# A change to a kernel

A Trainium2 kernel in raw Bass. Each change is traced through the code before it is run; then its result is given, and at the end why.

## The inputs

From the reference program:

~~~python
kernel_name = 'mk_decoder_postln_d1_seqx_r4_c392f3'
~~~

The reference program's inputs, by name, type and shape:

~~~text
x: float32 [2, 512, 1024]
ctx_4096: float32 [2, 1024, 1024]
L0_attn_Wq: float32 [1024, 1024]
L0_attn_Wk: float32 [1024, 1024]
L0_attn_Wv: float32 [1024, 1024]
L0_attn_Wo: float32 [1024, 1024]
L0_xattn_x1_scale: float32 [1]
L0_xattn_x1_zp: float32 [1]
L0_xattn_x2_scale: float32 [1]
L0_xattn_x2_zp: float32 [1]
L0_ffn_g_codes: int32 [2752, 1024]
L0_ffn_g_absmax: float32 [2752, 16]
L0_ffn_g_lora_a: float32 [1024, 16]
L0_ffn_g_lora_b: float32 [16, 2752]
L0_ffn_u_codes: int32 [2752, 1024]
L0_ffn_u_absmax: float32 [2752, 16]
L0_ffn_u_lora_a: float32 [1024, 16]
L0_ffn_u_lora_b: float32 [16, 2752]
L0_ffn_d_codes: int32 [1024, 2752]
L0_ffn_d_absmax: float32 [1024, 43]
L0_ffn_d_lora_a: float32 [2752, 16]
L0_ffn_d_lora_b: float32 [16, 1024]
~~~

## The kernel

This version passes the check below. Parts that the changes do not touch are left out, as marked.

~~~python
from contextlib import ExitStack
import numpy as np
import concourse.bass as bass
from concourse import mybir
ALU = mybir.AluOpType
ACT = mybir.ActivationFunctionType
AX_X = mybir.AxisListType.X
F32 = mybir.dt.float32
# ... lines 9 to 14 stand in the diff
TOK = B * S
TT = TOK // P
ST = S // P
KT = D // P
HEADS = 16
HD = D // HEADS
PAIRS = HEADS // 2
DFF = 2752
FT = -(-DFF // P)
FP = FT // 2
QB = 64
R = 16
NSRC = 1024
SLOTS = 4
EPS = 1e-5
MASKED = -1e30
ROUND = 1.5 * 2.0 ** 23
QMID = 128.0
NF4 = [-1.0, -0.6961928009986877, -0.5250730514526367, -0.39491748809814453, -0.28444138169288635,
# ... lines 34 to 40 stand in the diff
    hi = ctx.enter_context(nc.sbuf_tensor(f"{name}_hi", [P, SLOTS, BANK], F32R))
    lo = ctx.enter_context(nc.sbuf_tensor(f"{name}_lo", [P, SLOTS, BANK], F32R))
    return raw, hi, lo
def three_products(nc, out, a_hi, a_lo, b_hi, b_lo, start, stop):
    nc.tensor.matmul(out, a_hi, b_hi, start=start, stop=False)
    nc.tensor.matmul(out, a_hi, b_lo, start=False, stop=False)
    return nc.tensor.matmul(out, a_lo, b_hi, start=False, stop=stop)
def qkv_phase(nc, act_hi, act_lo, qkv, xT, w_qkv):
    NPASS = 3 * D // BANK
    with ExitStack() as ctx:
        x_raw = ctx.enter_context(nc.sbuf_tensor("x_raw", [P, 2, TOK], F32))
        w_raw, w_hi, w_lo = weight_split_slots(ctx, nc, "w_qkv")
        acc = ctx.enter_context(nc.psum_tensor("qkv_acc", [P, TT, BANK], F32))
        sem = lambda n: ctx.enter_context(nc.semaphore(n))
# ... lines 55 to 58 left out
        w_hi_done = sem("w_hi_done")
        w_lo_done = sem("w_lo_done")
# ... lines 61 to 66 left out
        def _(sp):
            for kt in range(KT):
                if kt >= 2:
                    sp.wait_ge(x_lo_done, kt - 1)
                sp.dma_start(x_raw[:, kt % 2, :], xT[kt]).then_inc(x_landed[kt % 2], 16)
        @block.gpsimd
        def _(pool):
            with pool.Fori(0, NPASS) as n:
                for kt in range(KT):
                    pool.wait_ge(w_lo_done, n * KT + (kt + 1))
                    pool.dma_start(w_raw[:, kt % SLOTS, :], w_qkv[bass.ds(n * KT + kt, 1)].rearrange("a p n -> p (a n)")
                                   ).then_inc(w_landed[kt % SLOTS], 16)
        def split_hi(act, n, kt):
            act.wait_ge(w_landed[kt % SLOTS], n * 32 + 16 * (kt // SLOTS + 1))
            act.wait_ge(w_used, n * KT + (kt + 1))
            nc.scalar.activation(w_hi[:, kt % SLOTS, :], w_raw[:, kt % SLOTS, :], ACT.Copy).then_inc(w_hi_done, 1)
        def split_lo(dve, n, kt):
            dve.wait_ge(w_hi_done, n * KT + (kt + 1))
            nc.vector.tensor_tensor(w_lo[:, kt % SLOTS, :], w_raw[:, kt % SLOTS, :],
                                    w_hi[:, kt % SLOTS, :].bitcast(F32), ALU.subtract).then_inc(w_lo_done, 1)
        @block.scalar
        def _(act):
            for kt in range(KT):
                act.wait_ge(x_landed[kt % 2], 16 * (kt // 2 + 1))
                nc.scalar.activation(act_hi[:, kt, :], x_raw[:, kt % 2, :], ACT.Copy).then_inc(x_hi_done, 1)
                if kt < SLOTS:
                    split_hi(act, 0, kt)
            def turn(n, last):
                for kt in range(SLOTS, KT):
                    split_hi(act, n, kt)
                if not last:
                    for kt in range(SLOTS):
                        split_hi(act, n + 1, kt)
                for t in range(0, TT, 2):
                    act.wait_ge(acc_done, n * TT + (t + 1))
                    nc.scalar.activation(qkv[:, t, bass.ds(n * BANK, BANK)], acc[:, t, :], ACT.Copy
                                         ).then_inc(even_out, 1)
# ... lines 104 to 107 left out
        def _(dve):
            dve.sem_inc(w_lo_done, SLOTS)
            for kt in range(KT):
                dve.wait_ge(x_hi_done, kt + 1)
                nc.vector.tensor_tensor(act_lo[:, kt, :], x_raw[:, kt % 2, :], act_hi[:, kt, :].bitcast(F32),
                                        ALU.subtract).then_inc(x_lo_done, 1)
                if kt < SLOTS:
                    split_lo(dve, 0, kt)
            def turn(n, last):
                for kt in range(SLOTS, KT):
                    split_lo(dve, n, kt)
                if not last:
                    for kt in range(SLOTS):
                        split_lo(dve, n + 1, kt)
                for t in range(1, TT, 2):
                    dve.wait_ge(acc_done, n * TT + (t + 1))
                    nc.vector.tensor_copy(qkv[:, t, bass.ds(n * BANK, BANK)], acc[:, t, :]).then_inc(odd_out, 1)
# ... lines 125 to 128 left out
        def _(pe):
            pe.sem_inc(w_used, SLOTS)
            pe.sem_inc(even_out, TT // 2)
            pe.sem_inc(odd_out, TT // 2)
            with pe.Fori(0, NPASS) as n:
                for kt in range(KT):
                    pe.wait_ge(x_lo_done, kt + 1)
                    pe.wait_ge(w_lo_done, n * KT + (kt + 1 + SLOTS))
# ... lines 137 to 144 left out
                    if kt == KT - 1:
                        last.then_inc(acc_done, 1)
                        pe.wait_ge(acc_done, n * TT + TT)
                        pe.sem_inc(w_used, 1)
                    else:
                        last.then_inc(w_used, 1)
def attention_phase(nc, act_hi, act_lo, qkv, ident, ident_r, mask_r, rope):
    UB = 2 + 8 * (PAIRS - 1) + 6
    CR = 2
    with ExitStack() as ctx:
        sb = lambda n, s, d=F32: ctx.enter_context(nc.sbuf_tensor(n, s, d))
        ps = lambda n, s: ctx.enter_context(nc.psum_tensor(n, s, F32))
        sem = lambda n: ctx.enter_context(nc.semaphore(n))
# ... lines 158 to 193 left out
        scale = float(HD) ** -0.5
        LAST = PAIRS - 1
# ... lines 196 to 199 left out
        def tile_units(b, hp, i):
            first = b * UB + 2 + hp * 8
# ... lines 202 to 220 left out
        def _(sp):
# ... lines 222 to 226 left out
        def _(pool):
# ... lines 228 to 230 left out
            def rotate(b, hp):
                for m in range(2):
                    it2 = (b * PAIRS + hp) * 2 + m
                    src = raw(m, b, hp)
# ... lines 235 to 249 left out
        def _(pe):
# ... lines 251 to 272 left out
            def turn_probs(b, hp, i):
                pe.wait_ge(diag_done, step(b, hp, i) + 1 + CR)
                first, units = tile_units(b, hp, i)
# ... lines 276 to 283 left out
            def values(b, hp, i):
                first, units = tile_units(b, hp, i)
# ... lines 286 to 289 left out
                for j in range(i + 1):
                    flat = lambda pt: pt[:, i % 2, j].rearrange("p h q -> p (h q)")
# ... lines 292 to 320 left out
        def _(act):
# ... lines 322 to 327 left out
            def exps(b, hp, i):
# ... lines 329 to 334 left out
                for h in range(2):
                    last = nc.scalar.activation(prob[:, i % 2, h, 0:n], score[:, i % 2, h, 0:n], ACT.Exp,
                                                bias=neg_max[:, i % 2, h:h + 1], scale=scale,
# ... lines 338 to 385 left out
        def _(dve):
# ... lines 387 to 417 left out
            def out_lo(b, hp):
                dve.wait_ge(out_hi_done, b * PAIRS + hp + 1 + CR)
                for h in range(2):
                    r = slice(h * HD, (h + 1) * HD)
                    part = lambda a: a[r, bass.ds(hp, 1), bass.ds(b * S, S)].rearrange("p a (t q) -> p a t q", t=ST)
                    last = nc.vector.tensor_tensor(part(act_lo), out_ps[r, :, h:h + 1].rearrange("p t a q -> p a t q"),
# ... lines 424 to 459 left out
        self.eng, self.sem, self.count = eng, sem, 0
# ... lines 461 to 464 left out
def row_stats(nc, dve, x, stats, mv):
    done = dve.chain
# ... lines 467 to 471 left out
        last = nc.vector.bn_aggr(mv[:, t], stats[:, t])
    done(last)
def inverse_root(nc, dve, mv, rstd, var_ready, root_done):
    done = dve.chain
# ... lines 476 to 485 left out
        self.eng, self.chain = eng, Chain(eng, sem)
def norm_tensors(ctx, nc, name):
    sb = lambda n, s: ctx.enter_context(nc.sbuf_tensor(f"{name}_{n}", s, F32))
    sem = lambda n: ctx.enter_context(nc.semaphore(f"{name}_{n}"))
    return (sb("stats", [P, TT, 2, 6]), sb("mv", [P, TT, 2]), sb("rstd", [P, 4, TT]),
            sem("chain"), sem("var_ready"), sem("root_done"))
# ... lines 492 to 496 left out
def output_phase(nc, act_hi, act_lo, x1, ctx_q, x, w_o, ctx_dram, scales, qc):
    NPASS = D // BANK
    NC = B * KT
    with ExitStack() as ctx:
# ... lines 501 to 503 left out
        stats, mv, rstd, chain, var_ready, root_done = norm_tensors(ctx, nc, "ln1")
        sem = lambda n: ctx.enter_context(nc.semaphore(n))
# ... lines 506 to 512 left out
        w_hi_done = sem("o_w_hi_done")
        w_lo_done = sem("o_w_lo_done")
# ... lines 515 to 520 left out
        def _(sp):
# ... lines 522 to 527 left out
        def _(pool):
# ... lines 529 to 548 left out
        def _(act):
# ... lines 550 to 556 left out
        def _(dve):
# ... lines 558 to 562 left out
            def split(u):
                dve.wait_ge(w_hi_done, u + 1)
                nc.vector.tensor_tensor(w_lo[:, u % SLOTS, :], w_raw[:, u % SLOTS, :],
                                        w_hi[:, u % SLOTS, :].bitcast(F32), ALU.subtract).then_inc(w_lo_done, 1)
# ... lines 567 to 584 left out
        def _(pe):
            for n in range(NPASS):
                for kt in range(KT):
                    u = n * KT + kt
                    pe.wait_ge(w_lo_done, u + 1)
# ... lines 590 to 597 left out
                    if kt == KT - 1:
                        pe.wait_ge(acc_done, (n + 1) * TT)
                        pe.sem_inc(w_used, 1)
                    else:
                        last.then_inc(w_used, 1)
def cross_phase(nc, x1, ctx_q, qc, ident, ident_b):
    with ExitStack() as ctx:
        sb = lambda n, s, d=F32: ctx.enter_context(nc.sbuf_tensor(n, s, d))
        sem = lambda n: ctx.enter_context(nc.semaphore(n))
# ... lines 607 to 614 left out
        stats, mv, rstd, chain, var_ready, root_done = norm_tensors(ctx, nc, "ln2")
# ... lines 616 to 639 left out
        def _(pool):
            nc.gpsimd.memset(ones[:], 1.0).then_inc(ones_set, 1)
        @block.tensor
        def _(pe):
# ... lines 644 to 662 left out
        def _(act):
            for t in range(TT):
                act.wait_ge(q_turned, t + 1)
                nc.scalar.activation(q1T[:, :, t * P:(t + 1) * P], turned[:, t % 2], ACT.Copy).then_inc(q_copied, 1)
            root_on_scalar(nc, act, rstd, var_ready, root_done)
        @block.vector
        def _(dve):
            v = Vec(dve, chain)
            for b in range(B):
                dve.wait_ge(col_done, b + 1)
                nc.vector.tensor_scalar(col_term[:, b], acc[:, b], qc[:, 6:7], None, ALU.mult).then_inc(col_out, 1)
# ... lines 674 to 686 left out
            def finish(t):
# ... lines 688 to 693 left out
                v.chain(nc.vector.scalar_tensor_tensor(out=x1[:, t], in0=y, scalar=qc[:, 8:9], in1=x1[:, t],
                                                       op0=ALU.mult, op1=ALU.add))
# ... lines 696 to 702 left out
            finish(TT - 1)
            row_stats(nc, v, x1, stats, mv)
            inverse_root(nc, v, mv, rstd, var_ready, root_done)
# ... lines 706 to 725 stand in the diff
        hi_done = sem("x_hi_copied")
        lo_done = sem("x_lo_copied")
        t_done = sem("t_done")
        t_low_done = sem("t_low_done")
        t_sum_done = sem("t_sum_done")
        t_hi_done = sem("t_hi_done")
        block = ctx.enter_context(nc.Block())
# ... lines 733 to 739 stand in the diff
                if t >= 2:
                    pe.wait_ge(lo_done, t - 1)
                for kt in range(KT):
                    last = nc.tensor.transpose(turned[:, t % 2, kt], x2[:, t, kt * P:(kt + 1) * P], ident[:])
                last.then_inc(turned_done, 1)
            pe.wait_ge(lo_done, TT)
            pe.wait_ge(a_lo_done, 1)
            for n in range(2):
                c = slice(n * BANK, (n + 1) * BANK)
                for kt in range(KT):
                    both = dict(out=t_ps[:, c], lhsT=a_split[:, kt], rhs=act_hi[:, kt, c])
                    if kt == 0:
                        nc.tensor.matmul(**both, start=True, stop=False)
                    nc.tensor.matmul(t_ps[0:R2, c], a_split[:, kt, 0:R2], act_lo[:, kt, c], start=False,
                                     stop=False, skip_group_check=True)
                    if kt:
                        last = nc.tensor.matmul(**both, start=False, stop=kt == KT - 1)
            last.then_inc(t_done, 1)
        @block.scalar
# ... lines 759 to 766 stand in the diff
            act.wait_ge(t_done, 1)
            nc.scalar.activation(t_low[:], t_ps[R2:2 * R2, :], ACT.Copy).then_inc(t_low_done, 1)
            act.wait_ge(t_sum_done, 1)
            for g in range(2):
# ... lines 771 to 780 stand in the diff
                nc.vector.tensor_tensor(act_lo[:, :, c], turned[:, t % 2], act_hi[:, :, c].bitcast(F32), ALU.subtract
                                        ).then_inc(lo_done, 1)
            dve.wait_ge(t_low_done, 1)
# ... lines 784 to 814 stand in the diff
        code_landed = [sem(f"code_landed{i}") for i in range(2)]
        scale_landed = [sem(f"scale_landed{i}") for i in range(2)]
# ... lines 817 to 824 stand in the diff
        w_ready = sem("w_ready")
        w_hi_done = sem("f_w_hi_done")
        w_lo_done = sem("f_w_lo_done")
        zero_set = sem("zero_set")
        ad_ready = sem("ad_ready")
        pool_passed = sem("pool_passed")
        g_done = sem("g_done")
# ... lines 832 to 888 stand in the diff
                    pool.sem_inc(pool_passed, 1)
                    nc.gpsimd.tensor_copy(b_split[:, e], b_raw[:, e]).then_inc(b_hi_done, 1)
                    pool.wait_ge(b_hi_done, p * 2 + (e + 1))
                    low = slice(2 * R, 4 * R)
                    nc.gpsimd.tensor_tensor(b_split[low, e], b_raw[low, e], b_split[low, e].bitcast(F32),
# ... lines 894 to 1081 stand in the diff
        y_added = sem("l_y_added")
        out_ready = sem("out_ready")
        stored = sem("stored")
        block = ctx.enter_context(nc.Block())
        @block.sync
        def _(sp):
            sp.dma_start(b_raw[:], lora_b).then_inc(b_landed, 16)
            for t in range(TT):
                sp.wait_ge(out_ready, t + 1)
                sp.dma_start(out[t * P:(t + 1) * P, :], y[:, t]).then_inc(stored, 16)
# ... lines 1092 to 1104 stand in the diff
                    pe.wait_ge(y_added, t - 1)
                for n in range(2):
                    c = slice(n * BANK, (n + 1) * BANK)
                    last = nc.tensor.matmul(y_ps[:, t % 2, c], td[:, t * P:(t + 1) * P], b_split[:, c],
                                            start=True, stop=True)
                last.then_inc(y_done, 1)
        @block.vector
        def _(dve):
# ... lines 1113 to 1119 stand in the diff
            for t in range(TT):
                dve.wait_ge(y_done, t + 1)
                nc.vector.tensor_tensor(y[:, t], y[:, t], y_ps[:, t % 2], ALU.add).then_inc(y_added, 1)
            dve.wait_ge(y_added, TT)
# ... lines 1124 to 1127 left out
def constants_phase(nc, ident, ident_b, ident_r, mask_r):
    with nc.semaphore("const_step") as step, nc.sbuf_tensor("mask", [P, P], F32) as mask, nc.Block() as block:
        @block.gpsimd
        def _(pool):
            nc.gpsimd.memset(ident[:], 0.0).then_inc(step, 1)
# ... lines 1133 to 1142 left out
def program(nc, xT, x, w_qkv, w_o, ctx_dram, rope, s1, z1, s2, z2, codes, scales, gu_lora_a, gu_lora_b, d_lora_a,
            d_lora_b, out):
    with ExitStack() as ctx:
        sb = lambda n, s, d=F32: ctx.enter_context(nc.sbuf_tensor(n, s, d))
        act_hi = sb("act_hi", [P, KT, TOK], F32R)
        act_lo = sb("act_lo", [P, KT, TOK], F32R)
        ident = sb("ident", [P, P])
        ident_b = sb("ident_b", [P, P], BF16)
        with nc.sbuf_tensor("ident_r", [P, P], F32R) as ident_r, nc.sbuf_tensor("mask_r", [P, P], F32R) as mask_r:
            constants_phase(nc, ident, ident_b, ident_r, mask_r)
            with nc.sbuf_tensor("qkv", [P, TT, 3 * D], F32) as qkv:
                qkv_phase(nc, act_hi, act_lo, qkv, xT, w_qkv)
                attention_phase(nc, act_hi, act_lo, qkv, ident, ident_r, mask_r, rope)
        x1 = sb("x1", [P, TT, D])
        with nc.sbuf_tensor("ctx_q", [P, B * KT, NSRC], BF16) as ctx_q, nc.sbuf_tensor("qc", [P, 16], F32) as qc:
# ... lines 1158 to 1168 stand in the diff
    cs = np.stack([np.cos(ang), np.sin(ang)]).astype(np.float32)
    cs = np.repeat(cs, 2, axis=2)
    return cs.reshape(2, ST, P, HD).transpose(2, 0, 1, 3)
def kernel(**inputs):
    import concourse.bacc as _bacc
    from concourse.bass_utils import run_bass_kernel_spmd as _run
    g = {k: np.asarray(v) for k, v in inputs.items()}
    f = {k[7:]: v for k, v in g.items() if k.startswith("L0_ffn_")}
    pad = FT * P - DFF
    x = g["x"].reshape(TOK, D)
# ... lines 1179 to 1189 left out
    codes = pairs([up_codes(f["g_codes"]), up_codes(f["u_codes"]),
# ... lines 1191 to 1193 left out
    scales = np.stack([pairs([gs[b], us[b], d_scales[b]]) for b in range(2)])
# ... lines 1195 to 1198 left out
    arrays = {
        "in_xT": x.T.reshape(KT, P, TOK),
        "in_x": x,
        "in_w_qkv": np.concatenate([tiles(g["L0_attn_W" + c]) for c in "qkv"]),
        "in_w_o": tiles(g["L0_attn_Wo"]),
        "in_ctx": g["ctx_4096"].reshape(B * KT, P, NSRC),
        "in_rope": rope_table(),
        "in_s1": g["L0_xattn_x1_scale"], "in_z1": g["L0_xattn_x1_zp"],
        "in_s2": g["L0_xattn_x2_scale"], "in_z2": g["L0_xattn_x2_zp"],
        "in_codes": codes,
# ... lines 1209 to 1215 stand in the diff
    nc = _bacc.Bacc("TRN2", target_bir_lowering=False, num_devices=1)
    args = [nc.dram_tensor(k, v.shape, mybir.dt.from_np(v.dtype), kind="ExternalInput").ap() for k, v in arrays.items()]
    out = nc.dram_tensor("out", (TOK, D), F32, kind="ExternalOutput").ap()
    program(nc, *args, out)
    r = _run(nc, [arrays], core_ids=[0])
    return r.results[0]["out"].reshape(B, S, D)
~~~

## The check

Each version is built for the chip and then run in the instruction-level simulator with its race detector on. The run must end, and the outputs must be finite and agree with the reference within bounds. A version can fail by a data race, a semaphore race, a deadlock, NaN or inf, wrong values, a read of memory that it has not written, or a refusal by the build. The simulator fills memory that was never written with NaN and refuses most reads of bytes that still belong to an earlier tile. The race detector takes semaphore waits and drains, with what follows from them, as order. Queue order serves between TensorE's matmuls and transposes, except in the row-tile case below; on another engine it does not order a compute instruction's write after an earlier compute instruction's read, whatever the distance. It also counts as data races, when nothing orders them, two engines on one PSUM bank and 32-partition quadrant, reads included; two matmuls from different row tiles of one tiling mode into one bank and quadrant; and two Pool instructions in which different Q7 cores both read or both write the same 16 partitions, the cores being counted from each operand's start partition. A wait on an engine's compute instruction covers its earlier compute instructions. Most reads of SBUF or PSUM bytes last written under another tensor's name are refused, padding included.

## Change 1, to the kernel above

~~~diff
--- before.py
+++ after.py
@@ -9,6 +9,7 @@
 F32R = mybir.dt.float32r
 BF16 = mybir.dt.bfloat16
 I32 = mybir.dt.int32
+I16 = mybir.dt.int16
 P = 128
 BANK = 512
 B, S, D = 2, 512, 1024
@@ -34,7 +35,7 @@
        -0.18477343022823334, -0.09105003625154495, 0.0, 0.07958029955625534, 0.16093020141124725,
        0.2461123019456863, 0.33791524171829224, 0.44070982933044434, 0.5626170039176941,
        0.7229568362236023, 1.0]
-LADDER = [(k, -NF4[k] * 4.0 ** k) if k < 7 else (k, NF4[k] * 2.0 ** (5 - 2 * (k - 8))) for k in range(2, 16, 2)]
+LADDER = [(k, -NF4[k] * 4.0 ** k) if k < 7 else (k, NF4[k] * 2.0 ** (5 - 2 * (k - 8))) for k in (1, 3, 5, 8, 10, 12, 14)]
 NL = len(LADDER)
 def weight_split_slots(ctx, nc, name):
     raw = ctx.enter_context(nc.sbuf_tensor(f"{name}_raw", [P, SLOTS, BANK], F32))
@@ -706,20 +707,18 @@
             for t in range(TT):
                 last = normalize(nc, x1[:, t], x1[:, t], mv, rstd, t)
             v.chain(last)
-def turn_phase(nc, act_hi, act_lo, x2, ident, lora_t, ad, lora_a, d_lora_a):
+def turn_phase(nc, act_hi, act_lo, x2, ident, lora_t, lora_a):
     R2 = 2 * R
     with ExitStack() as ctx:
         sb = lambda n, s, d=F32: ctx.enter_context(nc.sbuf_tensor(n, s, d))
         sem = lambda n: ctx.enter_context(nc.semaphore(n))
         a_raw = sb("a_raw", [P, KT, R2])
         a_split = sb("a_split", [P, KT, 2 * R2], F32R)
-        ad_raw = sb("ad_raw", [P, FT, R])
         t_low = sb("t_low", [R2, TOK])
         t_sum = sb("t_sum", [R2, TOK])
         turned = ctx.enter_context(nc.psum_tensor("x_turned", [P, 2, KT, P], F32))
         t_ps = ctx.enter_context(nc.psum_tensor("t_ps", [2 * R2, TOK], F32))
         a_landed = sem("a_landed")
-        ad_landed = sem("ad_landed")
         a_hi_done = sem("a_hi_done")
         a_lo_done = sem("a_lo_done")
         turned_done = sem("x_turned_done")
@@ -733,7 +732,6 @@
         @block.sync
         def _(sp):
             sp.dma_start(a_raw[:], lora_a.rearrange("(k p) r -> p k r", p=P)).then_inc(a_landed, 16)
-            sp.dma_start(ad_raw[:], d_lora_a.rearrange("(k p) r -> p k r", p=P)).then_inc(ad_landed, 16)
         @block.tensor
         def _(pe):
             for t in range(TT):
@@ -759,8 +757,6 @@
         def _(act):
             act.wait_ge(a_landed, 16)
             nc.scalar.activation(a_split[:, :, 0:R2], a_raw[:], ACT.Copy).then_inc(a_hi_done, 1)
-            act.wait_ge(ad_landed, 16)
-            nc.scalar.activation(ad[:, :, 0:R], ad_raw[:], ACT.Copy).then_inc(a_hi_done, 1)
             for t in range(TT):
                 act.wait_ge(turned_done, t + 1)
                 nc.scalar.activation(act_hi[:, :, t * P:(t + 1) * P], turned[:, t % 2], ACT.Copy).then_inc(hi_done, 1)
@@ -771,10 +767,9 @@
                 nc.scalar.activation(lora_t[g * R2:(g + 1) * R2, :], t_sum[:], ACT.Copy).then_inc(t_hi_done, 1)
         @block.vector
         def _(dve):
-            dve.wait_ge(a_hi_done, 2)
+            dve.wait_ge(a_hi_done, 1)
             nc.vector.tensor_tensor(a_split[:, :, R2:2 * R2], a_raw[:], a_split[:, :, 0:R2].bitcast(F32),
                                     ALU.subtract).then_inc(a_lo_done, 1)
-            nc.vector.tensor_tensor(ad[:, :, R:2 * R], ad_raw[:], ad[:, :, 0:R].bitcast(F32), ALU.subtract)
             for t in range(TT):
                 dve.wait_ge(hi_done, t + 1)
                 c = slice(t * P, (t + 1) * P)
@@ -784,31 +779,30 @@
             nc.vector.tensor_tensor(t_sum[:], t_ps[0:R2, :], t_low[:], ALU.add).then_inc(t_sum_done, 1)
             dve.wait_ge(t_hi_done, 1)
             nc.vector.tensor_tensor(lora_t[2 * R2:3 * R2, :], t_sum[:], lora_t[0:R2, :].bitcast(F32), ALU.subtract)
-def ffn_phase(nc, act_hi, act_lo, y, td_ps, lora_t, ad, codes, scales, lora_b):
-    NU = 6
+def ffn_phase(nc, act_hi, act_lo, y, td_ps, lora_t, codes, scales, lora_b, d_lora_a):
     R6 = 6 * R
     W = D
+    ST2 = 2 * NL
+    C = 2
+    LAST = FP - 1
     with ExitStack() as ctx:
         sb = lambda n, s, d=F32: ctx.enter_context(nc.sbuf_tensor(n, s, d))
         ps = lambda n, s: ctx.enter_context(nc.psum_tensor(n, s, F32))
         sem = lambda n: ctx.enter_context(nc.semaphore(n))
         code = sb("code", [P, 2, W], I32)
-        pos = sb("pos", [P, W], I32)
-        term = sb("term", [P, 3, W])
-        value = sb("value", [P, W])
+        neg = sb("neg", [P, 2, W], I16)
+        pos = sb("pos", [P, 2, W], I16)
+        term = sb("term", [P, 2, 2, W])
+        value = sb("value", [P, 2, W])
         weight = sb("weight", [P, 2, W])
-        gu_hi = sb("gu_hi", [P, 2, KT, P], F32R)
-        gu_lo = sb("gu_lo", [P, 2, KT, P], F32R)
-        d_hi = sb("d_hi", [P, 2, D], F32R)
-        d_lo = sb("d_lo", [P, 2, D], F32R)
-        h = sb("h", [P, TOK])
-        h_hi = sb("h_hi", [P, 2, TOK], F32R)
-        h_lo = sb("h_lo", [P, 2, TOK], F32R)
+        gu_hi = sb("gu_hi", [P, 4, KT, P], F32R)
+        gu_lo = sb("gu_lo", [P, 4, KT, P], F32R)
+        d_w = sb("d_w", [P, 2, D])
+        h = sb("h", [P, 2, TOK])
         b_raw = sb("b_raw", [R6, 2, 2 * P])
         b_split = sb("b_split", [R6, 2, 2 * P], F32R)
-        ad_now = sb("ad_now", [P, 2, 2 * R], F32R)
-        zero = sb("ffn_zero", [P, 2 * R], F32R)
-        zero_f = sb("ffn_zero_f", [P, 2 * R])
+        ad_now = sb("ad_now", [P, 2, 2 * R])
+        zero = sb("ffn_zero", [P, TT * 2 * R])
         g_ps = ps("g_ps", [P, TOK])
         u_ps = ps("u_ps", [P, TOK])
         y_ps = ps("y_ps", [P, 2, BANK])
@@ -817,8 +811,7 @@
         b_landed = [sem(f"b_landed{i}") for i in range(2)]
         b_hi_done = sem("b_hi_done")
         b_ready = sem("b_ready")
-        pos_ready = sem("pos_ready")
-        neg_ready = sem("neg_ready")
+        ladders = sem("ladders")
         pos_fixed = sem("pos_fixed")
         term_ready = sem("term_ready")
         step_done = sem("step_done")
@@ -832,57 +825,52 @@
         u_done = sem("u_done")
         relu_done = sem("relu_done")
         h_done = sem("h_done")
-        h_hi_done = sem("h_hi_done")
-        h_lo_done = sem("h_lo_done")
         y_done = sem("y_done")
         y_added = sem("y_added")
         d_used = sem("d_used")
         block = ctx.enter_context(nc.Block())
-        NS = NL + 1
-        LAST = FP - 1
         def wait(eng, sem, value):
             if not isinstance(value, int) or value > 0:
                 eng.wait_ge(sem, value)
         @block.sync
         def _(sp):
-            for s in (g_done, u_done, relu_done, h_done, h_hi_done, h_lo_done, y_done, y_added, d_used):
-                sp.sem_inc(s, 1)
-            def load_codes(n, k):
-                sp.dma_start(code[:, k % 2, :].rearrange("p (a n) -> p a n", a=1),
-                             codes[bass.ds(n, 1)].rearrange("a p n -> p a n")).then_inc(code_landed[k % 2], 16)
-            def load_scales(n, k):
+            for s in (g_done, u_done, relu_done, h_done, y_done, y_added, d_used):
+                sp.sem_inc(s, C)
+            def load_codes(n, a):
+                sp.dma_start(code[:, a:a + 1, :], codes[bass.ds(n, 1)].rearrange("a p n -> p a n")
+                             ).then_inc(code_landed[a], 16)
+            def load_scales(n, a):
                 for b in range(2):
                     src = scales[b, bass.ds(n, 1)].broadcast_to([QB, W])
-                    sp.dma_start(weight[b * QB:(b + 1) * QB, k % 2, :], src).then_inc(scale_landed[k % 2], 16)
-            def turn(p, ks):
-                for k in ks:
-                    n = p * NU + k
-                    if not (p is LAST and k + 1 == NU):
-                        wait(sp, w_lo_done, n)
-                        load_scales(n + 1, k + 1)
-                    if not (p is LAST and k + 2 >= NU):
-                        wait(sp, step_done, n * NS + 4)
-                        load_codes(n + 2, k + 2)
-            load_codes(0, 0)
-            load_codes(1, 1)
-            load_scales(0, 0)
-            turn(0, range(NU))
+                    sp.dma_start(weight[b * QB:(b + 1) * QB, a, :], src).then_inc(scale_landed[a], 16)
+            def turn(p, duos):
+                for d in duos:
+                    duo = p * 3 + d
+                    for a in range(2):
+                        wait(sp, ladders, duo * 4 + 2 * (a + 1))
+                        load_codes((duo + 1) * 2 + a, a)
+                    for a in range(2):
+                        if d < 2:
+                            wait(sp, w_lo_done, p * 4 + (2 * d + a + 1))
+                        else:
+                            wait(sp, w_ready, duo * 2 + (a + 1))
+                        load_scales((duo + 1) * 2 + a, a)
+            for a in range(2):
+                load_codes(a, a)
+                load_scales(a, a)
+            turn(0, range(3))
             with sp.Fori(1, LAST) as p:
-                turn(p, range(NU))
-            turn(LAST, range(NU))
+                turn(p, range(3))
+            turn(LAST, range(2))
         @block.gpsimd
         def _(pool):
-            nc.gpsimd.memset(zero_f[:], 0.0).then_inc(zero_set, 1)
-            pool.wait_ge(zero_set, 1)
-            nc.gpsimd.tensor_copy(zero[:], zero_f[:]).then_inc(zero_set, 1)
+            nc.gpsimd.memset(zero[:], 0.0).then_inc(zero_set, 1)
             with pool.Fori(0, FP) as p:
-                pool.wait_ge(d_used, p + 1)
-                pool.sem_inc(pool_passed, 1)
-                nc.gpsimd.tensor_copy(ad_now[:], ad[:, bass.ds(p * 2, 2), :]).then_inc(ad_ready, 1)
-                pool.wait_ge(ad_ready, p + 1)
-                pool.sem_inc(pool_passed, 1)
+                pool.wait_ge(d_used, p + C)
+                pool.dma_start(ad_now[:], d_lora_a[bass.ds(p, 1)].rearrange("a p e r -> p (a e) r")
+                               ).then_inc(ad_ready, 16)
                 for e in range(2):
-                    pool.wait_ge(u_done, p * 2 + (e - 1 if e else 0) + 1)
+                    pool.wait_ge(u_done, p * 2 + e - 1 + C)
                     pool.dma_start(b_raw[:, e:e + 1, :], lora_b[bass.ds(p * 2 + e, 1)].rearrange("a r n -> r a n")
                                    ).then_inc(b_landed[e], 16)
                     pool.wait_ge(b_landed[e], p * 16 + 16)
@@ -894,188 +882,187 @@
                                             ALU.subtract).then_inc(b_ready, 1)
                     pool.wait_ge(b_ready, p * 2 + (e + 1))
                     pool.sem_inc(pool_passed, 1)
-        def slot(k):
-            if k < 4:
-                return (t[:, k % 2].rearrange("p k n -> p (k n)") for t in (gu_hi, gu_lo))
-            return (t[:, k - 4] for t in (d_hi, d_lo))
-        def unit_of(p, k):
-            return (p, k) if k >= 0 else (p - 1, k + NU)
         @block.scalar
         def _(act):
+            def make_ladders(p, d):
+                duo = p * 3 + d
+                for a in range(2):
+                    act.wait_ge(code_landed[a], 16 * (duo + 1))
+                    if a == 0:
+                        wait(act, term_ready, duo * ST2)
+                    nc.scalar.activation(neg[:, a], code[:, a], ACT.Copy, scale=-256.0, bias=-129 * 128.0
+                                         ).then_inc(ladders, 1)
+                    nc.scalar.activation(pos[:, a], code[:, a], ACT.Copy, scale=256.0, bias=-7 * 256.0
+                                         ).then_inc(ladders, 1)
+            def make_terms(p, d, extra=None):
+                duo = p * 3 + d
+                for j, (first, scale) in enumerate(LADDER):
+                    if extra and j in extra:
+                        extra[j]()
+                    for a in range(2):
+                        back = (2 * (j - 2) + a + 1) if j >= 2 else (a - 1 if j == 0 else a - 3)
+                        wait(act, step_done, duo * ST2 + back)
+                        if j == 0:
+                            wait(act, ladders, duo * 4 + (2 * a + 1))
+                        if first == 8:
+                            wait(act, pos_fixed, duo * 2 + (a + 1))
+                        src = (neg if first < 8 else pos)[:, a].bitcast(BF16)
+                        nc.scalar.activation(term[:, a, j % 2], src, ACT.Copy, scale=scale).then_inc(term_ready, 1)
             def split_hi(p, k):
-                wait(act, w_ready, p * NU + (k + 1))
-                if k in (0, 2):
-                    wait(act, g_done, p * 2 + (k // 2 + 1))
-                elif k in (1, 3):
-                    wait(act, u_done, p * 2 + (k // 2 + 1))
-                else:
-                    wait(act, d_used, p + 1)
-                hi, _ = slot(k)
-                nc.scalar.activation(hi, weight[:, k % 2], ACT.Copy).then_inc(w_hi_done, 1)
+                wait(act, w_ready, p * 6 + (k + 1))
+                wait(act, u_done if k % 2 else g_done, p * 2 + (k // 2 - 1 + C))
+                nc.scalar.activation(gu_hi[:, k].rearrange("p k n -> p (k n)"), weight[:, k % 2], ACT.Copy
+                                     ).then_inc(w_hi_done, 1)
             def relu(p, e):
-                wait(act, g_done, p * 2 + (e + 2))
-                wait(act, h_lo_done, p * 2 + (e + 1))
-                nc.scalar.activation(h[:], g_ps[:], ACT.Relu).then_inc(relu_done, 1)
-            def split_h(p, e):
-                wait(act, h_done, p * 2 + (e + 2))
-                wait(act, d_used, p + 1)
-                nc.scalar.activation(h_hi[:, e], h[:], ACT.Copy).then_inc(h_hi_done, 1)
-            def unit(p, k, before=(), tail=(), end=()):
-                n = p * NU + k
-                act.wait_ge(code_landed[k % 2], p * (NU * 8) + 16 * (k // 2 + 1))
-                wait(act, term_ready, n * NL)
-                c = code[:, k % 2]
-                nc.scalar.activation(pos[:], c, ACT.Copy, scale=2.0 ** 24, bias=-7 * 2.0 ** 24).then_inc(pos_ready, 1)
-                wait(act, pos_ready, n + 1)
-                nc.scalar.activation(c, c, ACT.Copy, scale=-2.0 ** 24, bias=-129 * 2.0 ** 23).then_inc(neg_ready, 1)
-                for f in before:
-                    f()
-                for j, (first, scale) in enumerate(LADDER):
-                    wait(act, step_done, n * NS + (j - 1 if j >= 3 else (0, -2, -1)[j]))
-                    if j == 0:
-                        wait(act, neg_ready, n + 1)
-                    if first == 8:
-                        wait(act, pos_fixed, n + 1)
-                    src = (c if first < 7 else pos[:]).bitcast(F32)
-                    nc.scalar.activation(term[:, j % 3], src, ACT.Copy, scale=scale).then_inc(term_ready, 1)
-                for f in end:
-                    f()
-            unit(0, 0)
-            unit(0, 1, before=[lambda: split_hi(0, 0)])
-            def turn(p, last):
-                unit(p, 2, before=[lambda: split_hi(p, 1)], end=[lambda: relu(p, 0)])
-                unit(p, 3, before=[lambda: split_hi(p, 2)])
-                unit(p, 4, before=[lambda: split_hi(p, 3), lambda: split_h(p, 0)], end=[lambda: relu(p, 1)])
-                unit(p, 5, before=[lambda: split_hi(p, 4)])
-                if last:
-                    split_hi(p, 5)
-                    split_h(p, 1)
-                else:
-                    unit(p + 1, 0, before=[lambda: split_hi(p, 5), lambda: split_h(p, 1)])
-                    unit(p + 1, 1, before=[lambda: split_hi(p + 1, 0)])
+                wait(act, g_done, p * 2 + (e + 1 + C))
+                wait(act, d_used, p + C)
+                nc.scalar.activation(h[:, e], g_ps[:], ACT.Relu).then_inc(relu_done, 1)
+            def three_duos(p, extra_first):
+                make_ladders(p, 0)
+                make_terms(p, 0, extra_first)
+                make_ladders(p, 1)
+                split_hi(p, 0)
+                split_hi(p, 1)
+                make_terms(p, 1)
+                make_ladders(p, 2)
+                split_hi(p, 2)
+                split_hi(p, 3)
+                make_terms(p, 2, {5: lambda: relu(p, 0)})
+            three_duos(0, None)
             with act.Fori(0, LAST) as p:
-                turn(p, False)
-            turn(LAST, True)
+                three_duos(p + 1, {4: lambda: relu(p, 1)})
+            relu(LAST, 1)
         @block.vector
         def _(dve):
+            def fix_pos(p, d):
+                duo = p * 3 + d
+                for a in range(2):
+                    wait(dve, ladders, duo * 4 + (2 * a + 2))
+                    nc.vector.tensor_scalar(pos[:, a].bitcast(BF16), pos[:, a].bitcast(BF16), -2.0 ** -100, 2.0 ** 120,
+                                            ALU.max, ALU.mult).then_inc(pos_fixed, 1)
+            def chain(p, d, adds=(), first_add=0):
+                duo = p * 3 + d
+                adds = list(adds)
+                done = 0
+                for j, (first, _) in enumerate(LADDER):
+                    for a in range(2):
+                        wait(dve, term_ready, duo * ST2 + (2 * j + a + 1))
+                        if j == 0:
+                            wait(dve, w_ready, duo * 2)
+                            nc.vector.tensor_scalar(value[:, a], term[:, a, 0], NF4[first + 1], NF4[0],
+                                                    ALU.min, ALU.max).then_inc(step_done, 1)
+                        else:
+                            wait(dve, step_done, duo * ST2 + (2 * (j - 1) + a + 1))
+                            nc.vector.scalar_tensor_tensor(out=value[:, a], in0=term[:, a, j % 2],
+                                                           scalar=NF4[first + 1], in1=value[:, a],
+                                                           op0=ALU.min, op1=ALU.max).then_inc(step_done, 1)
+                        done += 1
+                        if adds and done > first_add:
+                            adds.pop(0)()
+                for a in range(2):
+                    wait(dve, scale_landed[a], 32 * (duo + 1))
+                    wait(dve, step_done, duo * ST2 + (ST2 - 1 + a))
+                    if d == 2:
+                        wait(dve, d_used, p + C)
+                    nc.vector.tensor_tensor(d_w[:, a] if d == 2 else weight[:, a], weight[:, a], value[:, a], ALU.mult
+                                            ).then_inc(w_ready, 1)
+                for f in adds:
+                    f()
             def split_lo(p, k):
-                wait(dve, w_hi_done, p * NU + (k + 1))
-                hi, lo = slot(k)
-                nc.vector.tensor_tensor(lo, weight[:, k % 2], hi.bitcast(F32), ALU.subtract).then_inc(w_lo_done, 1)
+                wait(dve, w_hi_done, p * 4 + (k + 1))
+                flat = lambda t: t[:, k].rearrange("p k n -> p (k n)")
+                nc.vector.tensor_tensor(flat(gu_lo), weight[:, k % 2], flat(gu_hi).bitcast(F32), ALU.subtract
+                                        ).then_inc(w_lo_done, 1)
             def make_h(p, e):
-                wait(dve, relu_done, p * 2 + (e + 2))
-                wait(dve, u_done, p * 2 + (e + 2))
-                nc.vector.tensor_tensor(h[:], h[:], u_ps[:], ALU.mult).then_inc(h_done, 1)
-            def split_h(p, e):
-                wait(dve, h_hi_done, p * 2 + (e + 2))
-                nc.vector.tensor_tensor(h_lo[:, e], h[:], h_hi[:, e].bitcast(F32), ALU.subtract).then_inc(h_lo_done, 1)
+                wait(dve, relu_done, p * 2 + (e + 1 + C))
+                wait(dve, u_done, p * 2 + (e + 1 + C))
+                nc.vector.tensor_tensor(h[:, e], h[:, e], u_ps[:], ALU.mult).then_inc(h_done, 1)
             def add_y(p, i):
-                wait(dve, y_done, p * (2 * TT) + (i + 2))
+                wait(dve, y_done, p * (2 * TT) + (i + 1 + C))
                 o = y[:, i // 2, (i % 2) * BANK:(i % 2 + 1) * BANK]
                 nc.vector.tensor_tensor(o, o, y_ps[:, i % 2], ALU.add).then_inc(y_added, 1)
-            def unit(p, k, after_first=(), adds=()):
-                n = p * NU + k
-                adds = list(adds)
-                wait(dve, pos_ready, n + 1)
-                wait(dve, neg_ready, n + 1)
-                nc.vector.tensor_scalar(pos[:].bitcast(F32), pos[:].bitcast(F32), -2.0 ** -100, 2.0 ** 120,
-                                        ALU.max, ALU.mult).then_inc(pos_fixed, 1)
-                wait(dve, w_ready, n)
-                nc.vector.tensor_scalar(value[:], code[:, k % 2].bitcast(F32), NF4[1], None, ALU.min
-                                        ).then_inc(step_done, 1)
-                for j, (first, _) in enumerate(LADDER):
-                    wait(dve, term_ready, n * NL + (j + 1))
-                    wait(dve, step_done, n * NS + (j + 1))
-                    nc.vector.scalar_tensor_tensor(out=value[:], in0=term[:, j % 3], scalar=NF4[first + 1],
-                                                   in1=value[:], op0=ALU.min, op1=ALU.max).then_inc(step_done, 1)
-                    if j == 0:
-                        for f in after_first:
-                            f()
-                    elif adds:
-                        adds.pop(0)()
-                for f in adds:
-                    f()
-                wait(dve, scale_landed[k % 2], p * (NU * 16) + 32 * (k // 2 + 1))
-                wait(dve, step_done, n * NS + NS)
-                nc.vector.tensor_tensor(weight[:, k % 2], weight[:, k % 2], value[:], ALU.mult).then_inc(w_ready, 1)
-            unit(0, 0)
-            unit(0, 1, after_first=[lambda: split_lo(0, 0)])
-            def turn(p, last):
-                y_adds = [lambda i=i: add_y(p, i) for i in range(2 * TT)]
-                unit(p, 2, after_first=[lambda: split_lo(p, 1)])
-                unit(p, 3, after_first=[lambda: split_lo(p, 2)])
+            def three_duos(p, middle, adds):
+                fix_pos(p, 0)
+                chain(p, 0)
+                fix_pos(p, 1)
+                split_lo(p, 0)
+                split_lo(p, 1)
+                middle()
+                chain(p, 1, adds[:TT], ST2 - TT)
+                fix_pos(p, 2)
+                split_lo(p, 2)
+                split_lo(p, 3)
+                chain(p, 2, adds[TT:])
+            three_duos(0, lambda: None, [])
+            with dve.Fori(0, LAST) as p:
                 make_h(p, 0)
-                unit(p, 4, after_first=[lambda: split_lo(p, 3), lambda: split_h(p, 0)])
-                unit(p, 5, after_first=[lambda: split_lo(p, 4)])
-                make_h(p, 1)
-                if last:
-                    split_lo(p, 5)
-                    split_h(p, 1)
-                    for f in y_adds:
-                        f()
-                else:
-                    unit(p + 1, 0, after_first=[lambda: split_lo(p, 5), lambda: split_h(p, 1)], adds=y_adds[:NL])
-                    unit(p + 1, 1, after_first=[lambda: split_lo(p + 1, 0)], adds=y_adds[NL:])
-            with dve.Fori(0, LAST) as p:
-                turn(p, False)
-            turn(LAST, True)
+                three_duos(p + 1, lambda: make_h(p, 1), [lambda i=i: add_y(p, i) for i in range(2 * TT)])
+            make_h(LAST, 0)
+            make_h(LAST, 1)
+            for i in range(2 * TT):
+                add_y(LAST, i)
         @block.tensor
         def _(pe):
-            pe.wait_ge(zero_set, 2)
             halves = [slice(n * BANK, (n + 1) * BANK) for n in range(2)]
-            for c in halves:
-                nc.tensor.matmul(td_ps[:, c], zero[:], act_hi[:, 0, c], start=True, stop=False)
+            td_flat = td_ps[:].rearrange("p t r -> p (t r)")
+            pe.wait_ge(zero_set, 1)
+            nc.tensor.matmul(td_flat, zero[:, 0:P], zero[:], start=True, stop=False)
             def up(p, e, g):
                 k = 2 * e + (0 if g else 1)
-                pe.wait_ge(w_lo_done, p * NU + (k + 1))
-                pe.wait_ge(relu_done if g else h_done, p * 2 + (e + 1))
+                wait(pe, w_lo_done, p * 4 + (k + 1))
+                wait(pe, relu_done if g else h_done, p * 2 + (e + C))
                 out = g_ps if g else u_ps
                 for c in halves:
                     for kt in range(KT):
-                        three_products(nc, out[:, c], gu_hi[:, k % 2, kt], gu_lo[:, k % 2, kt],
+                        three_products(nc, out[:, c], gu_hi[:, k, kt], gu_lo[:, k, kt],
                                        act_hi[:, kt, c], act_lo[:, kt, c], kt == 0, False)
                     if g:
-                        pe.wait_ge(b_ready, p * 2 + (e + 1))
+                        wait(pe, b_ready, p * 2 + (e + 1))
                     cols = slice(0, P) if g else slice(P, 2 * P)
                     last = nc.tensor.matmul(out[:, c], b_split[:, e, cols], lora_t[:, c], start=False, stop=True)
                 last.then_inc(g_done if g else u_done, 1)
             def down(p):
-                pe.wait_ge(h_lo_done, p * 2 + 3)
-                pe.wait_ge(ad_ready, p + 1)
-                for e in range(2):
-                    for c in halves:
-                        nc.tensor.matmul(td_ps[:, c], ad_now[:, e], h_hi[:, e, c], start=False, stop=False,
-                                         skip_group_check=True)
-                        nc.tensor.matmul(td_ps[0:R, c], ad_now[:, e, 0:R], h_lo[:, e, c], start=False, stop=False,
-                                         skip_group_check=True)
-                pe.wait_ge(w_lo_done, p * NU + NU)
+                wait(pe, h_done, p * 2 + (2 + C))
+                wait(pe, ad_ready, p * 16 + 16)
+                wait(pe, w_ready, p * 6 + 6)
                 for i in range(2 * TT):
-                    pe.wait_ge(y_added, p * (2 * TT) + max(i - 1, 0) + 1)
+                    wait(pe, y_added, p * (2 * TT) + (i - 1 + C))
                     t, n = slice(i // 2 * P, (i // 2 + 1) * P), halves[i % 2]
                     for e in range(2):
-                        last = three_products(nc, y_ps[:, i % 2], h_hi[:, e, t], h_lo[:, e, t],
-                                              d_hi[:, e, n], d_lo[:, e, n], e == 0, e == 1)
+                        if i % 2:
+                            nc.tensor.matmul(td_ps[:, i // 2], h[:, e, t], ad_now[:, e], start=False, stop=False,
+                                             skip_group_check=True)
+                        last = nc.tensor.matmul(y_ps[:, i % 2], h[:, e, t], d_w[:, e, n], start=e == 0, stop=e == 1)
                     last.then_inc(y_done, 1)
-                pe.wait_ge(y_done, p * (2 * TT) + (2 * TT + 1))
+                wait(pe, y_done, p * (2 * TT) + (2 * TT + C))
                 pe.sem_inc(d_used, 1)
-            with pe.Fori(0, FP) as p:
-                for e in range(2):
-                    up(p, e, True)
-                    up(p, e, False)
+            up(0, 0, True)
+            with pe.Fori(0, LAST) as p:
+                up(p, 0, False)
+                up(p, 1, True)
+                up(p, 1, False)
+                up(p + 1, 0, True)
                 down(p)
-            for c in halves:
-                nc.tensor.matmul(td_ps[:, c], zero[:], act_hi[:, 0, c], start=False, stop=True)
-def last_phase(nc, y, td_ps, lora_b, out):
+            up(LAST, 0, False)
+            up(LAST, 1, True)
+            up(LAST, 1, False)
+            down(LAST)
+            nc.tensor.matmul(td_flat, zero[:, 0:P], zero[:], start=False, stop=True)
+def last_phase(nc, y, td_ps, ident, lora_b, out):
     R2, R6 = 2 * R, 6 * R
     with ExitStack() as ctx:
         sb = lambda n, s, d=F32: ctx.enter_context(nc.sbuf_tensor(n, s, d))
         sem = lambda n: ctx.enter_context(nc.semaphore(n))
+        td_rows = sb("td_rows", [P, TT, R2])
         td = sb("td", [R6, TOK], F32R)
         b_raw = sb("bd_raw", [R6, D])
         b_split = sb("bd_split", [R6, D], F32R)
         stats, mv, rstd, chain, var_ready, root_done = norm_tensors(ctx, nc, "ln3")
+        td_turned = ctx.enter_context(nc.psum_tensor("td_turned", [R2, TOK], F32))
         y_ps = ctx.enter_context(nc.psum_tensor("yl_ps", [P, 2, D], F32))
         b_landed = sem("bd_landed")
+        rows_done = sem("td_rows_done")
+        turned_done = sem("td_turned_done")
         hi_done = sem("l_hi_done")
         lo_done = sem("l_lo_done")
         y_done = sem("l_y_done")
@@ -1092,13 +1079,19 @@
             sp.wait_ge(stored, 16 * TT)
         @block.scalar
         def _(act):
-            for g in range(2):
-                nc.scalar.activation(td[g * R2:(g + 1) * R2, :], td_ps[:], ACT.Copy).then_inc(hi_done, 1)
+            nc.scalar.activation(td_rows[:], td_ps[:], ACT.Copy).then_inc(rows_done, 1)
             act.wait_ge(b_landed, 16)
             nc.scalar.activation(b_split[:], b_raw[:], ACT.Copy).then_inc(hi_done, 1)
+            act.wait_ge(turned_done, 1)
+            for g in range(2):
+                nc.scalar.activation(td[g * R2:(g + 1) * R2, :], td_turned[:], ACT.Copy).then_inc(hi_done, 1)
             root_on_scalar(nc, act, rstd, var_ready, root_done)
         @block.tensor
         def _(pe):
+            pe.wait_ge(rows_done, 1)
+            for t in range(TT):
+                last = nc.tensor.transpose(td_turned[:, t * P:(t + 1) * P], td_rows[:, t], ident[:])
+            last.then_inc(turned_done, 1)
             pe.wait_ge(lo_done, 2)
             for t in range(TT):
                 if t >= 2:
@@ -1113,7 +1106,7 @@
             v = Vec(dve, chain)
             dve.wait_ge(hi_done, 3)
             low = slice(R2, 2 * R2)
-            nc.vector.tensor_tensor(td[2 * R2:3 * R2, :], td_ps[:], td[0:R2, :].bitcast(F32), ALU.subtract
+            nc.vector.tensor_tensor(td[2 * R2:3 * R2, :], td_turned[:], td[0:R2, :].bitcast(F32), ALU.subtract
                                     ).then_inc(lo_done, 1)
             nc.vector.tensor_tensor(b_split[low], b_raw[low], b_split[low].bitcast(F32), ALU.subtract
                                     ).then_inc(lo_done, 1)
@@ -1158,11 +1151,10 @@
             output_phase(nc, act_hi, act_lo, x1, ctx_q, x, w_o, ctx_dram, (s1, z1, s2, z2), qc)
             cross_phase(nc, x1, ctx_q, qc, ident, ident_b)
         lora_t = sb("lora_t", [6 * R, TOK], F32R)
-        ad = sb("ad", [P, FT, 2 * R], F32R)
-        turn_phase(nc, act_hi, act_lo, x1, ident, lora_t, ad, gu_lora_a, d_lora_a)
-        td_ps = ctx.enter_context(nc.psum_tensor("td_ps", [2 * R, TOK], F32))
-        ffn_phase(nc, act_hi, act_lo, x1, td_ps, lora_t, ad, codes, scales, gu_lora_b)
-        last_phase(nc, x1, td_ps, d_lora_b, out)
+        turn_phase(nc, act_hi, act_lo, x1, ident, lora_t, gu_lora_a)
+        td_ps = ctx.enter_context(nc.psum_tensor("td_ps", [P, TT, 2 * R], F32))
+        ffn_phase(nc, act_hi, act_lo, x1, td_ps, lora_t, codes, scales, gu_lora_b, d_lora_a)
+        last_phase(nc, x1, td_ps, ident, d_lora_b, out)
 def rope_table():
     inv = (1.0 / 10000.0 ** (np.arange(0, HD, 2, dtype=np.float32) / HD)).astype(np.float32)
     ang = np.arange(S, dtype=np.float32)[:, None] * inv[None]
@@ -1209,7 +1201,7 @@
         "in_scales": scales,
         "in_gu_lora_a": np.concatenate([f["g_lora_a"], f["u_lora_a"]], axis=1),
         "in_gu_lora_b": gu_b,
-        "in_d_lora_a": np.pad(f["d_lora_a"], ((0, pad), (0, 0))),
+        "in_d_lora_a": np.pad(f["d_lora_a"], ((0, pad), (0, R))).reshape(FP, 2, P, 2 * R).transpose(0, 2, 1, 3),
         "in_d_lora_b": np.concatenate([f["d_lora_b"]] * 6),
     }
     arrays = {k: np.ascontiguousarray(v) for k, v in arrays.items()}
~~~

### Trace

Step 1. The diff, in order.
- An I16 dtype is added. LADDER's first codes become 1, 3, 5, 8, 10, 12, 14.
- turn_phase drops ad, ad_raw, ad_landed and one a_hi_done increment.
- ffn_phase tensors: int16 neg/pos, two-chunk term/value, four-slot gu_hi/gu_lo, fp32 d_w, h, ad_now and zero.
- Semaphores: a shared ladders; C = 2 as the head start.
- SP, Pool, ACT, DVE and PE streams are rewritten. PE now issues up(p + 1, 0, True) before down(p).
- td_ps becomes [P, TT, 2R]. last_phase adds td_rows, td_turned and transposes.
- d_lora_a is padded and laid out as [FP, P, 2, 2R] on the host.

Constants: KT = TT = 8, FT = 22, FP = 11, LAST = 10, NL = 7, ST2 = 14.

Step 2. turn_phase. ACT now increments a_hi_done once, for a_split. DVE waits a_hi_done 1, and PE waits `a_lo_done, 1`. The removed ad split had no other waiter here. This closes.

Step 3. Ladder values. neg = -256*code - 16512. Code 0 gives 0xBF80, which is -1.0 in bf16, and each further code divides by 4. Code 15 gives -20352, inside int16. Step j = 0 with first = 1: code 0 gives 4*NF4[1], lifted to NF4[0]; code 1 gives NF4[1]; code 2 gives -0.174, cut to NF4[2]. First = 3 and 5 supply codes 3 to 6. pos = 256*code - 1792: code 7 is 0, code 8 is 0x0100 = 2^-125, code 6 is 0xFF00, finite and negative. After max and mult these are 0, 2^-5 and -2^20, exact in bf16. First = 8 gives 0 at code 7 and NF4[8] at code 8. First = 14 gives NF4[14], and 1.0 at code 15. All sixteen values come out right.

Step 4. SBUF space in bytes. Persistent: act_hi, act_lo and x1 98304, ident 512, ident_b 256, lora_t 4096, so 103168. ffn_phase: code 8192, neg and pos 8192, term 16384, value 8192, weight 8192, gu_hi and gu_lo 32768, d_w 8192, h 8192, b_raw and b_split 4096, ad_now 256, zero 1024, so 103680. The total is 206848, against about 208 KiB usable. It fits.

Step 5. PSUM. g_ps, u_ps and y_ps take two banks each; td_ps takes 1 KiB. Whether the allocation pads td_ps to a bank is not shown by any printed line, and the Trainium skill does not say. The opening zero matmul covers all 128 partitions and 256 columns with start=True. Later start=False writes therefore accumulate, which agrees with the PSUM page of the Trainium skill.

Step 6. Could ACT overwrite a term slot too early? For j = 0, back = a - 1. The previous duo's j = 6 read ends at count 14*duo - 14 + 12 + a + 1 = 14*duo + a - 1, which is equal. For j = 1, back = a - 3 matches j = 5. For j = 2, a = 0 the wait is +1, the j = 0 read. The value reuse is held by `wait(dve, w_ready, duo * 2)`, and pos by `wait(act, term_ready, duo * ST2)`, ladders and pos_fixed. No hole is found here.

Step 7. SP. codes slot a is reloaded after ladders duo*4 + 2(a + 1), when both ACT reads are complete. scales slot a is reloaded after split_lo for d < 2, or after the product for d = 2. Each duo adds 32 to scale_landed[a], with the next pair issued only afterwards. The waits match.

Step 8. Slots read by PE. gu_hi[k] at turn p needs up(p - 1, k // 2) finished, count 2 + 2(p - 1) + k // 2 + 1 = 2p + k // 2 + 1. The wait is `p * 2 + (k // 2 - 1 + C)`, the same number. h[:, e] is guarded by `wait(act, d_used, p + C)`, and d_w by the same count on DVE.

Step 9. Does moving up(p + 1, 0, True) ahead of down(p) leave any producer waiting for down(p)? The DVE side: up(1, 0, True) needs w_lo_done 1*4 + 1 = 5. It comes from split_lo(1, 0), issued after chain(1, 0), before any add_y(0, i). make_h(0, 0) before it needs relu_done 3 and u_done 3, both obtainable. w_hi_done 5 comes from split_hi(1, 0), which needs g_done 3. relu(0, 1) inside ACT's terms needs g_done 4, produced by up(0, 1, True). DVE and ACT do not block it.

Step 10. The same question for Pool. Inside up with g true PE has `wait(pe, b_ready, p * 2 + (e + 1))`. For up(1, 0, True) this is b_ready >= 3. Pool's loop for p = 0 passes `pool.wait_ge(d_used, p + C)` at d_used = 2, supplied by SP's sem_inc(s, C). It loads both b slots and raises b_ready to 1, then 2. The e = 1 wait is u_done >= 2, already met. No initial increment of b_ready is in SP's list.

Pool trip p = 1 begins with the wait d_used >= 3. Only `pe.sem_inc(d_used, 1)` at the end of down(0) can make it 3. In PE's loop trip p = 0 the order is up(0, 0, False), up(0, 1, True), up(0, 1, False), up(1, 0, True), down(0). PE therefore sits at b_ready >= 3 inside up(1, 0, True), with down(0) behind it. Pool, before its first b load of trip 1, sits at d_used >= 3. Pool issues its stream in order, so the b load cannot pass the ad_now wait. Each holds the other: d_used stays 2 and b_ready stays 2. No other line increments either one. The cycle does not depend on timing.

Step 11. Remaining places. The host's d_lora_a reshape gives [11, 128, 2, 32], and the DMA view is [128, 2, 32], equal to ad_now. In last_phase rows_done precedes the transposes and turned_done precedes the ACT copies. hi_done reaches 3 before DVE reads td_turned, so ACT and DVE do not share its banks at once. Rows 16 to 31 of td_turned are zero and add nothing to the sixfold lora_b product.

Step 12. Weighing. The padding of td_ps is an unseen point that might matter at build. The certain fault is the cycle in step 10: Pool's d_used wait for ad_now stands ahead of the b_split work that PE's early up(1, 0, True) needs. No data race or wrong value was found before that point. The forecast is that the run stops with PE and Pool waiting on each other in the first trip of PE's loop.

Verdict before the run: it deadlocks (chance of passing: 3 in 100).

### Result

The version deadlocked.

~~~text
DeadlockException: Deadlock detected!
simulate(): machine quiescent with 42 timeline(s) still parked — deadlock:
  core 0 I-3741: parked on SemWait { wait: SyncWait { sync_type: semaphore, id: 184, ant_name: Some("step_done"), wait_mode: sem_ge_reg, wait_value: None, wait_reg: Some("Activation_tmp_3738") }, receive_overhead_ns: 8 }
  core 0 I-4202: parked on SemWait { wait: SyncWait { sync_type: semaphore, id: 195, ant_name: Some("y_done"), wait_mode: sem_ge_reg, wait_value: None, wait_reg: Some("DVE_tmp_4199") }, receive_overhead_ns: 7 }
  core 0 I-4728: parked on SemWait { wait: SyncWait { sync_type: semaphore, id: 180, ant_name: Some("b_ready"), wait_mode: sem_ge_reg, wait_value: None, wait_reg: Some("PE_tmp_4725") }, receive_overhead_ns: 29 }
[cut]
~~~

## Trying a fix

Step 10 found this fault. The `b_ready` wait in PE_tmp_4725 is PE at count 3 in `up(1, 0, True)`. DVE's `y_done` and ACT's `step_done` waits follow from it. The rest of the message is cut. Pool's `b_split` work must precede its `d_used` wait.

~~~diff
--- before.py
+++ after.py
@@ -867,7 +867,4 @@
             nc.gpsimd.memset(zero[:], 0.0).then_inc(zero_set, 1)
             with pool.Fori(0, FP) as p:
-                pool.wait_ge(d_used, p + C)
-                pool.dma_start(ad_now[:], d_lora_a[bass.ds(p, 1)].rearrange("a p e r -> p (a e) r")
-                               ).then_inc(ad_ready, 16)
                 for e in range(2):
                     pool.wait_ge(u_done, p * 2 + e - 1 + C)
@@ -883,4 +880,7 @@
                     pool.wait_ge(b_ready, p * 2 + (e + 1))
                     pool.sem_inc(pool_passed, 1)
+                pool.wait_ge(d_used, p + C)
+                pool.dma_start(ad_now[:], d_lora_a[bass.ds(p, 1)].rearrange("a p e r -> p (a e) r")
+                               ).then_inc(ad_ready, 16)
         @block.scalar
         def _(act):
~~~

In trip 1 Pool needs only `u_done` 3 and 4, both raised before `up(1, 0, True)`, so `b_ready` reaches 3. `down(0)` then raises `d_used` to 3 and the `ad_now` load follows. `down(p)` still waits for its own `ad_ready`, and the reload still follows `d_used`. No space or count changes. The later trips close by the same counts. What remains is a race or a wrong value that the deadlock hid. Chance of passing: 87 in 100.

The patched version passed the check.

The run confirms that the trip closes once the `b_split` work stands ahead of the `d_used` wait, and that no race or wrong value lay behind the deadlock; the patched version was not run on a chip. The patch cures the fault and keeps the early `up(p + 1, 0, True)`. It gives up only the chance to start a trip's `ad_now` load before its b work.

## Why change 1 failed

The rule is in the code: each engine's stream stops at an unmet wait, so nothing behind that wait can serve the engine that would meet it. The kernel before the change also had a `d_used` wait ahead of the b loads. It was safe there because PE ran `down(p)` before any `up` of trip p + 1. The skill page on hangs lists unsatisfiable semaphore waits as a cause, so a chip would hang too (not run).

The trace in hindsight. The forecast was right. Step 10 decided it, and its counts recompute: `b_ready` stops at 2 and `d_used` at 2. Step 9 had cleared ACT and DVE as producers for the early call, which agrees with PE being parked on `b_ready`.

Step 5 left open whether `td_ps` is padded to a bank. The patched version keeps the same `td_ps`, so the check does not object to its placement. The byte total of 206848 in step 4 also recomputes.

To carry over. When a change moves one engine's next-trip work ahead of the current trip's closing step, check each helper engine's stream in order: a wait for that closing step must not stand before what the moved work needs.
